# A change to a kernel

A Trainium2 kernel in raw Bass. Each change is traced through the code before it is run; then its result is given, and at the end why.

## The inputs

From the reference program:

~~~python
kernel_name = 'mk_gnn_ffn_d1_gnn_r8_e6b54f'
_drawn_inputs = setup_inputs
def setup_inputs(seed: int=0):
    np.random.seed(seed)
    _w = jnp.asarray
    def _rec_inputs():
        import jax
        import jax.numpy as jnp
        _gk = jax.random.key(seed)
        x = -0.0006008 + 1.001 * jax.random.normal(jax.random.fold_in(_gk, 1), (6250, 256), jnp.float32)
        src = jax.random.randint(jax.random.fold_in(_gk, 2), (100000,), 0, 6250, jnp.int32)
        dst = jax.random.randint(jax.random.fold_in(_gk, 3), (100000,), 0, 6250, jnp.int32)
        _o = jnp.argsort(dst, stable=True)
        src = src[_o]
        dst = dst[_o]
        return (x, src, dst)
    x, src, dst = _rec_inputs()
    def _L0_gnn_setup():
        import jax, jax.numpy as jnp
        import numpy as np
        N_NODES = 1250
        N_EDGES = 40000
        D_IN = 256
        D_OUT = 256
        key = jax.random.key(seed)
        k1, k2, k3, k4 = jax.random.split(key, 4)
        x = jax.random.normal(k1, (N_NODES, D_IN), dtype=jnp.float32)
        edge_index = jax.random.randint(k2, (2, N_EDGES), 0, N_NODES, dtype=jnp.int64)
        weight = jax.random.normal(k3, (2 * D_IN, D_OUT), dtype=jnp.float32) / np.sqrt(2 * D_IN)
        bias = jax.random.normal(k4, (D_OUT,), dtype=jnp.float32)
        return {'x': x, 'edge_index': edge_index, 'weight': weight, 'bias': bias}
    _L0_gnn_all = _L0_gnn_setup()
    _L0_gnn_in = {k: v for k, v in _L0_gnn_all.items() if k in ('weight', 'bias')}
    del _L0_gnn_all
    def _L0_ffn_setup():
        import math
        import jax, jax.numpy as jnp
        import numpy as np
        CAPACITY_FACTOR = 1.25
        key = jax.random.key(seed)
        ks = jax.random.split(key, 5)
        B, L, D, F, E = (8, 1024, 256, 1024, 8)
        h = jax.random.normal(ks[0], (B, L, D), dtype=jnp.float32)
        gate_w = jax.random.normal(ks[1], (D, E), dtype=jnp.float32) * 0.02
        gate_b = jnp.zeros((E,), dtype=jnp.float32)
        w1 = jax.random.normal(ks[2], (E, D, F), dtype=jnp.float32) * (1.0 / math.sqrt(D))
        b1 = jnp.zeros((E, F), dtype=jnp.float32)
        w2 = jax.random.normal(ks[3], (E, F, D), dtype=jnp.float32) * (1.0 / math.sqrt(F))
        b2 = jnp.zeros((E, D), dtype=jnp.float32)
        return {'h': h, 'gate_w': gate_w, 'gate_b': gate_b, 'w1': w1, 'b1': b1, 'w2': w2, 'b2': b2}
    _L0_ffn_all = _L0_ffn_setup()
    _L0_ffn_in = {k: v for k, v in _L0_ffn_all.items() if k in ('gate_w', 'gate_b', 'w1', 'b1', 'w2', 'b2')}
    del _L0_ffn_all
    return {'x': x, 'src': src, 'dst': dst, 'L0_gnn_weight': _L0_gnn_in['weight'], 'L0_gnn_bias': _L0_gnn_in['bias'], 'L0_ffn_gate_w': _L0_ffn_in['gate_w'], 'L0_ffn_gate_b': _L0_ffn_in['gate_b'], 'L0_ffn_w1': _L0_ffn_in['w1'], 'L0_ffn_b1': _L0_ffn_in['b1'], 'L0_ffn_w2': _L0_ffn_in['w2'], 'L0_ffn_b2': _L0_ffn_in['b2']}
def setup_inputs(seed=0):
    import zlib
    import numpy as np
    out = dict(_drawn_inputs(seed))
    spreads = {'L0_ffn_gate_b': (0.0, 0.1), 'L0_ffn_b1': (0.0, 0.8), 'L0_ffn_b2': (0.0, 0.8)}
    factors = {}
    for name, (base, spread) in spreads.items():
        noise = np.random.default_rng([zlib.crc32(name.encode()), seed]).standard_normal(out[name].shape)
        drawn = base * np.exp(spread * noise) if base else spread * noise
        out[name] = jnp.asarray(drawn.astype(out[name].dtype))
    for name, factor in factors.items():
        out[name] = (out[name] * factor).astype(out[name].dtype)
    return out
~~~

## The kernel

This version passes the check below. Parts that the changes do not touch are left out, as marked.

~~~python
import numpy as np
import concourse.bass as bass
from concourse import mybir
from contextlib import ExitStack
FP32 = mybir.dt.float32
BF16 = mybir.dt.bfloat16
I32 = mybir.dt.int32
I16 = mybir.dt.int16
ALU = mybir.AluOpType
ACT = mybir.ActivationFunctionType
AX = mybir.AxisListType.X
P = 128
N = 6250
D = 256
E_EDGES = 100000
NB = -(-N // P)
LAST = N - (NB - 1) * P
TQ = 4
QE = TQ * P
QH = 98
NQ = 2 * QH
QS = 4
# ... lines 23 to 28 stand in the diff
ROWSA = (FULLQ - QH) // 16 * 16
NG = NB // XG
EX = 8
# ... lines 32 to 36 left out
SLOTS = CH * P
ROW = 260
C_OFF, C_RSTD, C_GATE, C_NODE = D, D + 1, D + 2, D + 3
EPS = 1e-5
AW = D + 1
TRIPS = NQ // QS
C0 = EX + 1
TABW = 2 * TRIPS + 6
# ... lines 45 to 53 left out
def gnn_moe_layer(nc, x, src, dst, gnn_w, gnn_b, gate_w, gate_b, w1, b1, w2, b2, out):
    ds = bass.ds
    xn_d = nc.dram_tensor("xn_d", (N, D), FP32, kind="Internal").ap()
# ... lines 57 to 59 left out
    with ctx:
        def sb(name, shape, dt):
            return ctx.enter_context(nc.sbuf_tensor(name, shape, dt))
        def pb(name, shape):
            return ctx.enter_context(nc.psum_tensor(name, shape, FP32))
        def sem(name):
            return ctx.enter_context(nc.semaphore(name))
        w1_sb = sb("w1_sb", [P, KD, EX * F], FP32)
# ... lines 68 to 75 stand in the diff
        tri = sb("tri", [P, P], BF16)
        ones = sb("ones", [P, P], BF16)
        lane = sb("lane", [P, P], BF16)
        block0 = sb("block0", [P, NB], FP32)
        node_id = sb("node_id", [P, NB], FP32)
# ... lines 81 to 84 left out
        off1 = sb("off1", [P, NB], FP32)
        rstd1 = sb("rstd1", [P, NB], FP32)
        gw_sb = sb("gw_sb", [P, 2 * KD, D], FP32)
        gb_sb = sb("gb_sb", [P, D], FP32)
# ... lines 89 to 99 stand in the diff
        xb = sb("xb", [P, D], FP32)
        cat = sb("cat", [P, 2 * D], FP32)
        cat_t = sb("cat_t", [P, 2 * KD, P], FP32)
        row = sb("row", [P, ROW], FP32)
        slot = sb("slot", [P, 1], I32)
# ... lines 105 to 116 left out
        sent = sb("sent", [P, ROW], FP32)
        xl = sb("xl", [P, D], FP32)
        w1_flat = w1_sb[:, :, :].rearrange("p k f -> p (k f)")
        w2_flat = w2_sb[:, :, :].rearrange("p j f -> p (j f)")
        def carve(flat, at, n):
            return flat[:, at:at + n]
        XW = XG * D
        xin = [carve(w1_flat, g * XW, XW) for g in range(NG)]
        at = NG * XW
# ... lines 126 to 130 left out
        at = 0
        dst_i = carve(w2_flat, at, 2 * QE).bitcast(I32)
        src_i = carve(w2_flat, at + 2 * QE, 2 * QE).bitcast(I32)
        dst_f = carve(w2_flat, at + 4 * QE, 2 * QE)
        src_f = carve(w2_flat, at + 6 * QE, 2 * QE)
# ... lines 136 to 144 stand in the diff
        ps_y = pb("ps_y", [P, 512])
        ps_h = pb("ps_h", [P, 512])
        ps_t = pb("ps_t", [P, JF, P])
# ... lines 148 to 152 left out
        pool_step = sem("pool_step")
        pool_turn = sem("pool_turn")
# ... lines 155 to 166 left out
        xn_out = sem("xn_out")
        stage_f = sem("stage_f")
        edges_t = sem("edges_t")
# ... lines 170 to 175 stand in the diff
        gathered = [sem(f"gathered{s}") for s in range(2 * TQ)]
# ... lines 177 to 183 stand in the diff
        xb_in = sem("xb_in")
        xb_free = sem("xb_free")
        cat_ready = sem("cat_ready")
# ... lines 187 to 229 left out
        def _(sp):
            def load_x(g):
                blocks = XG if g < NG - 1 else XG - 1
                pieces = ((0, 4), (4, XG)) if g == 0 else ((0, blocks),)
                for lo, hi in pieces:
                    sp.dma_start(xin[g][:, lo * D:hi * D].rearrange("p (b d) -> p b d", d=D),
                                 x[ds((g * XG + lo) * P, (hi - lo) * P), :].rearrange("(b p) d -> p b d", p=P)
                                 ).then_inc(xin_rest if lo else xin_in[g], 16)
# ... lines 238 to 241 left out
            def store_xn(g):
# ... lines 243 to 245 left out
                if g == NG - 1:
                    for lo, hi in ((0, LASTA), (LASTA, LAST)):
                        sp.dma_start(xn_d[(NB - 1) * P + lo:(NB - 1) * P + hi, :],
                                     xin[g][lo:hi, (XG - 1) * D:XG * D]).then_inc(xn_out, 16)
            load_x(0)
            sp.wait_ge(stage_clear, 2)
            for dram, staged in ((dst, dst_i), (src, src_i)):
                sp.dma_start(staged[0:QH, 0:QE],
                             dram[0:QH * QE].rearrange("(p e) -> p e", e=QE)).then_inc(stage_in, 16)
                sp.dma_start(staged[0:ROWSA, QE:2 * QE],
                             dram[QH * QE:(QH + ROWSA) * QE].rearrange("(p e) -> p e", e=QE)).then_inc(stage_in, 16)
# ... lines 257 to 286 left out
            last, end, t_reg = (sp.alloc_register(n) for n in ("last_node_slot", "chunk_end", "slot"))
# ... lines 288 to 306 left out
            def load_ys(u, kept=False):
                sp.load(code, ctab[0:1, ds(u, 1), :])
                first = sp.snap(code[0], min_val=0, max_val=EX * SLOTS)
# ... lines 310 to 326 left out
            def trip(t, node=True, chunk=True, known=None, rows=P, next_known=None, next_rows=P, next_node=True,
# ... lines 328 to 340 left out
                if chunk:
                    sp.wait_ge(xc_ready, u + 1)
                    sp.sem_inc(sp_turn, 1)
                    next_rows_in(t, u, prev)
                    load_ys(u)
            sp.wait_ge(qtab_ready, 2)
            sp.wait_ge(x1_out, 16)
            sp.sem_inc(sp_turn, 1)
# ... lines 349 to 351 left out
            with sp.Fori(0, EX - 1) as t:
                trip(t, chunk=False, weights=True)
                sp.wait_ge(disp_out, 16 * (t + 1))
                sp.sem_inc(sp_turn, 1)
# ... lines 356 to 360 left out
            with sp.Fori(0, PAIRS) as u:
# ... lines 362 to 366 left out
                sp.sem_inc(sp_turn, 1)
# ... lines 368 to 382 left out
            sp.sem_inc(sp_turn, 1)
# ... lines 384 to 389 left out
            sp.sem_inc(sp_turn, 1)
        @block.gpsimd
        def _(pool):
            pool.memset(xin[NG - 1][:, (XG - 1) * D:XG * D], 0.0).then_inc(stage_clear, 1)
            pool.wait_ge(stage_clear, 2)
            for dram, staged in ((dst, dst_i), (src, src_i)):
                pool.dma_start(staged[ROWSA:ROWSA + 1, QE:2 * QE],
                               dram[(QH + ROWSA) * QE:FULLQ * QE].rearrange("(p e) -> p e", p=1)).then_inc(tail_in, 16)
                pool.dma_start(staged[FULLQ - QH:FULLQ - QH + 1, QE:QE + TAIL],
                               dram[FULLQ * QE:E_EDGES].rearrange("(p e) -> p e", p=1)).then_inc(tail_in, 16)
# ... lines 400 to 405 left out
            pool.memset(ring[:, :, D:AW], 1.0).then_inc(pool_step, 1)
            pool.wait_ge(pool_step, 1)
# ... lines 408 to 417 left out
            pool.memset(sm[:, :], 0.0)
            pool.memset(row[:, :], 0.0)
# ... lines 420 to 425 stand in the diff
            pool.iota(rev[:, :], [[-1, EX]], base=EX, channel_multiplier=0, allow_small_or_imprecise_dtypes=True)
            pool.iota(rev9[:, :], [[-1, EX]], base=EX + RV, channel_multiplier=0,
                      allow_small_or_imprecise_dtypes=True)
            pool.iota(tabs[0][:, 0:2 * TABW], [[1, 2 * TABW]], base=0, channel_multiplier=0,
# ... lines 430 to 432 left out
            pool.tensor_copy(dst_f[0:QH, :], dst_i[0:QH, :])
            pool.tensor_copy(src_f[0:QH, :], src_i[0:QH, :]).then_inc(stage_f, 1)
            for view, dram in ((gb_sb[:, :], gnn_b.rearrange("(a n) -> a n", a=1).to_broadcast((P, D))),
                               (gateb_sb[:, :], gate_b.rearrange("(a n) -> a n", a=1).to_broadcast((P, EX))),
# ... lines 437 to 444 stand in the diff
                pool.wait_ge(ring_free, (t * QS + k) * TQ + j + 1)
                pool.sem_inc(pool_turn, 1)
                pool.indirect_dma_start(
                    ring[:, (k % 2) * TQ + j, 0:D], None, xn_d[:, :],
                    bass.IndirectOffsetOnAxis(ap=idx[:, k * TQ + j:k * TQ + j + 1], axis=0)
                ).then_inc(gathered[(k % 2) * TQ + j], 16)
            def dispatch(t, rows=P, fill=False):
                pool.wait_ge(x1_out, 16)
                if fill:
                    pool.sem_inc(pool_turn, 1)
                    pool.wait_ge(fill_out, 16 * (t + 1))
                    pool.sem_inc(pool_turn, 1)
                pool.wait_ge(row_ready, t + 1)
                pool.sem_inc(pool_turn, 1)
# ... lines 459 to 461 left out
            def results(t):
                pool.wait_ge(res_ready, late_slot(t) + 1)
                pool.sem_inc(pool_turn, 1)
# ... lines 465 to 472 left out
            def replay(r):
                s, use = r % NRB, r // NRB
                pool.wait_ge(replay_in[s], 16 * (use + 1))
                pool.sem_inc(pool_turn, 1)
# ... lines 477 to 484 left out
            def quad(t, k):
                for j in range(TQ):
                    gather(t, k, j)
# ... lines 488 to 506 left out
            pool.wait_ge(ring_free, 2 * TQ + NQ * TQ)
# ... lines 508 to 521 left out
            pool.sem_inc(pool_turn, 1)
# ... lines 523 to 531 left out
        def _(act):
# ... lines 533 to 538 left out
            def rstd_start(first, groups):
                lo, hi = first * XG, (first + groups) * XG
                act.wait_ge(var1_ready, first + groups)
# ... lines 542 to 548 stand in the diff
                                   ps[:, 0:TQ, 0:QH], ACT.Copy).then_inc(edges_copied, 1)
            act.wait_ge(edges_t, 5)
            act.activation(b1_t[:, :], ps_a[:, 0, 0:EX * JF], ACT.Copy).then_inc(edges_copied, 1)
            for g in range(NG):
                act.wait_ge(rstd_ready, g // 2 + 1)
                for b in range(XA):
                    c = g * XG + b
                    last = act.activation(xin[g][:, b * D:(b + 1) * D], xin[g][:, b * D:(b + 1) * D], ACT.Identity,
                                          scale=rstd1[:, c:c + 1], bias=off1[:, c:c + 1])
                last.then_inc(xn_act, 1)
                if g % 2 and g + 1 < NG:
                    rstd_start(g + 1, min(2, NG - g - 1))
# ... lines 561 to 566 stand in the diff
            code = [act.alloc_register(n) for n in ("chunk_row", "chunk_expert")]
            last, end, t_reg = (act.alloc_register(n) for n in ("last_node_slot", "chunk_end", "slot"))
            def prepare_node(t, known=None):
                if known is None:
                    act.load([blk], ntab[0:1, ds(t, 1)])
# ... lines 572 to 576 left out
                act.activation(cat[:, D:2 * D], acc[:, ds(known * AW, D)], ACT.Identity, scale=sm[:, 21:22]
                               ).then_inc(cat_ready, 1)
            def late_trip(t, node=True, prev=True, next_node=True, next_known=None):
                u = late_slot(t)
                c = u + 1
                if prev:
                    act.wait_ge(xl_ps, t + 1)
                    act.activation(cat_t[:, 0:KD, :], ps_a[:, 0:KD, :], ACT.Copy).then_inc(xlt_ready, 1)
                    exponent(t)
                    out_bias(c)
                if node:
                    act.wait_ge(cat_ps, t + 1)
                    act.activation(cat_t[:, :, :], ps_a[:, :, :], ACT.Copy).then_inc(catt_ready, 1)
# ... lines 590 to 593 left out
                act.activation(xc_t, ps_t[:, 0:KD, :], ACT.Copy).then_inc(xct_ready, 1)
# ... lines 595 to 613 left out
            def exponent(t):
# ... lines 615 to 619 left out
                act.activation(sent[:, :], row[:, :], ACT.Copy).then_inc(exp_ready, 1)
# ... lines 621 to 634 left out
            def hidden(c, h, ps=ps_h):
                act.wait_ge(hid_ps, 2 * c - 1 + h)
                act.activation(hid[:, h * 512:(h + 1) * 512], ps[:, :], ACT.Copy).then_inc(hid_ready, 1)
# ... lines 638 to 650 left out
            def trip(t, up=None, next_known=None):
                act.wait_ge(xl_ps, t + 1)
                act.activation(cat_t[:, 0:KD, :], ps_a[:, 0:KD, :], ACT.Copy).then_inc(xlt_ready, 1)
# ... lines 654 to 660 left out
                act.activation(cat_t[:, :, :], ps_a[:, :, :], ACT.Copy).then_inc(catt_ready, 1)
                if up is not None:
                    act.wait_ge(xc_ps, c)
                    act.activation(xc_t, ps_t[:, 0:KD, :], ACT.Copy).then_inc(xct_ready, 1)
# ... lines 665 to 667 left out
                act.wait_ge(ring_free, (t * QS + 2) * TQ + 2 * TQ)
# ... lines 669 to 698 left out
            with act.While(lambda: act.snap(t_reg) < act.snap(end)):
                late_trip(act.snap(t_reg, min_val=TRIPS, max_val=NSLOTS - 1), node=False, prev=False)
                act.reg_add(t_reg, t_reg, 1)
            out_bias(act.snap(t_reg) - LATE + 1)
        @block.tensor
        def _(pe):
# ... lines 705 to 717 stand in the diff
                    last.then_inc(edges_t, 1)
            pe.wait_ge(b1_in, 16)
# ... lines 720 to 766 stand in the diff
                c = u + 1
                def load_expert():
# ... lines 769 to 776 stand in the diff
                        last_ = pe.transpose(ps_a[:, k, :], cat[:, k * P:(k + 1) * P], ident[:, :])
                    last_.then_inc(cat_ps, 1)
# ... lines 779 to 783 left out
                def linear(h):
# ... lines 785 to 791 left out
                def up(h):
# ... lines 793 to 796 left out
                    to = ps_q[0] if h and not quads else ps_h
# ... lines 798 to 822 left out
                def gate():
# ... lines 824 to 833 left out
                def steps(*parts_):
                    def run():
                        for on, f, *args in parts_:
# ... lines 837 to 855 stand in the diff
                if quads:
                    for k in range(QS):
                        quad(t, k, plan[k])
                else:
                    steps((prev, gate), (node, cat_transposes), (chunk, load_expert), (node, linear, 0),
# ... lines 861 to 867 stand in the diff
            with pe.Fori(0, PAIRS) as u:
                trip(u * 2 + C0, u, up_half=True)
                trip(u * 2 + (C0 + 1), u, down_half=True)
            pe.load([last], ends[0:1, 0:1])
# ... lines 872 to 878 left out
            pe.load([end], ends[0:1, 1:2])
            with pe.While(lambda: pe.snap(t_reg) < pe.snap(end)):
                trip(pe.snap(t_reg, min_val=TRIPS, max_val=NSLOTS - 1), quads=False, node=False, prev=False)
# ... lines 882 to 891 stand in the diff
                dve.tensor_reduce(qmm[0:QH, 0:2], rows, AX, ALU.min)
                dve.tensor_reduce(qmm[0:QH, 2:4], rows, AX, ALU.max)
                dve.drain()
# ... lines 895 to 909 stand in the diff
                dve.drain()
                dve.tensor_reduce(ta[:, 0:TRIPS], ps_b[0:1, 0:NQ].rearrange("o (u k) -> o u k", k=QS), AX, ALU.min)
# ... lines 912 to 942 left out
                dve.tensor_copy(ends[:, 0:1], last_f[:, :]).then_inc(qtab_ready, 1)
# ... lines 944 to 950 left out
            def stats(g):
# ... lines 952 to 960 left out
                for b in range(XG):
                    last = dve.bn_aggr(mv1[:, o + 2 * b:o + 2 * b + 2], bn1[:, b * 6:(b + 1) * 6])
                last.then_inc(var1_ready, 1)
                dve.drain()
            def rstds(first, groups):
                lo, hi = first * XG, (first + groups) * XG
                var, mean, r, tmp = mv1[:, 2 * lo + 1:2 * hi:2], mv1[:, 2 * lo:2 * hi:2], nt1[:, lo:hi], ln1[:, lo:hi]
                dve.wait_ge(ln1_ready, first // 2 + 1)
# ... lines 969 to 976 left out
                dve.scalar_tensor_tensor(out=off1[:, lo:hi], in0=mean, scalar=-1.0, in1=rstd1[:, lo:hi],
                                         op0=ALU.mult, op1=ALU.mult).then_inc(rstd_ready, 1)
# ... lines 979 to 985 left out
            dve.memset(src_i[ROWSA:QH, QE:2 * QE], 0).then_inc(stage_clear, 1)
# ... lines 987 to 990 left out
            rstds(0, 2)
            for g in range(NG):
# ... lines 993 to 1050 stand in the diff
                    return dve.snap(blk, min_val=0, max_val=NB - 2)
                return known
            def prepare_node(t, known=None):
# ... lines 1054 to 1059 left out
            def chains(*steps):
                steps = [list(c) for c in steps if c]
# ... lines 1062 to 1069 left out
            def finish_row(t):
# ... lines 1071 to 1085 left out
                def s4():
                    dve.tensor_tensor(slot[:, :], sm[:, 23:24], sm[:, 24:25], ALU.add).then_inc(row_ready, 1)
                return [s0, s1, s2, s3, s4]
            def new_row(t, known):
                def s0():
# ... lines 1091 to 1093 left out
                    dve.scalar_tensor_tensor(out=row[:, 0:D], in0=ps_a[:, 0:KD, :].rearrange("p k d -> p (k d)"),
                                             scalar=sm[:, 6:7], in1=xb[:, :],
                                             op0=ALU.mult, op1=ALU.add).then_inc(xb_free, 1)
                    dve.tensor_copy(row[:, C_NODE:C_NODE + 1], node_id[:, ds(known, 1)])
                def s1():
                    dve.tensor_tensor(row[:, 0:D], row[:, 0:D], gb_sb[:, :], ALU.add).then_inc(x1_ready, 1)
# ... lines 1100 to 1119 left out
            def route(t):
# ... lines 1121 to 1124 left out
                def s1():
                    dve.tensor_reduce(sm[:, 16:17], g8[:, 0, :], AX, ALU.min).then_inc(logit_ready, 1)
# ... lines 1127 to 1131 left out
                def s4():
                    dve.tensor_scalar(hot[:, :], rev9[:, :], sm[:, 25:26], valid[:, ds(t, 1)],
                                      ALU.is_equal, ALU.mult).then_inc(hot_ready, 1)
                    dve.tensor_scalar(sm[:, 19:20], sm[:, 25:26], valid[:, ds(t, 1)], None, ALU.mult)
                return [s0, s1, s2, s3, s4]
            def choose(u, whole=True):
                least = float(P) if whole else 1.0
                have, cand, hit, take, full = (g8[0:1, r, :] for r in (4, 5, 4, 7, 7))
# ... lines 1140 to 1166 left out
                def s8():
                    dve.sem_inc(code_ready, 1)
                return [s0] + ([top_up] if whole else []) + [s1, s2, s3, s4, s5, s6, s7, s8]
            def result(u, t=None):
                c = u + 1
                y, keep, lim = b2_b, cat[:, 0:D], cat[:, D:2 * D]
                def s0():
# ... lines 1174 to 1177 left out
                    dve.scalar_tensor_tensor(out=y[:, :], in0=ps_y[:, 0:D], scalar=ys[:, C_GATE:C_GATE + 1],
                                             in1=b2_b[:, :], op0=ALU.mult, op1=ALU.add).then_inc(y_read, 1)
# ... lines 1180 to 1191 left out
                def s7():
                    dve.sem_inc(res_ready, 1)
# ... lines 1194 to 1206 left out
            def late_trip(t, known=None, node=True, prev=True, next_node=True, next_known=None):
# ... lines 1208 to 1211 left out
                chains(result(u, t if node else None), finish_row(t) if prev else [])
                chains(new_row(t, known) if node else [])
                if node:
                    dve.drain()
# ... lines 1216 to 1226 stand in the diff
                trip(t, pick=-1)
            with dve.Fori(0, PAIRS) as u:
# ... lines 1229 to 1236 stand in the diff
            with dve.While(lambda: dve.snap(t_reg) + 1 < dve.snap(last)):
                late_trip(dve.snap(t_reg, min_val=TRIPS, max_val=TABW - 4))
                dve.reg_add(t_reg, t_reg, 1)
            late_trip(dve.snap(t_reg, min_val=TRIPS, max_val=TABW - 4), next_known=NB - 1)
# ... lines 1241 to 1284 left out
~~~

## The check

Each version is built for the chip and then run in the instruction-level simulator with its race detector on. The run must end, and the outputs must be finite and agree with the reference within bounds. A version can fail by a data race, a semaphore race, a deadlock, NaN or inf, wrong values, a read of memory that it has not written, or a refusal by the build. The simulator fills memory that was never written with NaN and refuses most reads of bytes that still belong to an earlier tile.

## Change 1, to the kernel above

~~~diff
--- before.py
+++ after.py
@@ -23,6 +23,8 @@
 FULLQ = E_EDGES // QE
 TAIL = E_EDGES - FULLQ * QE
 PAD_DST = 16383
+GN = 32
+GB = P // GN
 XG = 7
 XA = 6
 LASTA = LAST // 16 * 16
@@ -68,8 +70,8 @@
         w2_sb = sb("w2_sb", [P, JF, EX * D], FP32)
         acc = sb("acc", [P, NB * AW], FP32)
         ring = sb("ring", [P, 2 * TQ, AW], FP32)
-        dst_t = sb("dst_t", [P, NQ + 3, TQ], I16)
-        src_t = sb("src_t", [P, NQ + 3, TQ], I16)
+        dst_t = sb("dst_t", [P, NQ + 1, TQ], I16)
+        src_t = sb("src_t", [P, NQ + 2, TQ], I16)
         idx = sb("idx", [P, QS * TQ], I32)
         sel = sb("sel", [P, 2, TQ, P], FP32)
         ident = sb("ident", [P, P], FP32)
@@ -89,11 +91,12 @@
         gatew_sb = sb("gatew_sb", [P, KD, EX], FP32)
         gateb_sb = sb("gateb_sb", [P, EX], FP32)
         b1_t = sb("b1_t", [P, EX * JF], FP32)
-        qtab = sb("qtab", [1, NQ + QS, 2], I16)
+        qtab = sb("qtab", [1, NQ + 1, 2], I16)
+        mask = sb("mask", [P, 2, GB], FP32)
         ntab = sb("ntab", [1, TABW], I16)
         valid = sb("valid", [P, TABW], FP32)
         ctab = sb("ctab", [1, NSLOTS, 2], I16)
-        ends = sb("ends", [1, 2], I16)
+        ends = sb("ends", [1, 3], I16)
         last_f = sb("last_f", [1, 1], FP32)
         seen = sb("seen", [P, EX], FP32)
         taken = sb("taken", [1, EX], FP32)
@@ -136,9 +139,17 @@
         at -= 2 * QE
         qmm = carve(w2_flat, at + 10 * QE, 4)
         qmi = carve(w2_flat, at + 10 * QE + 8, 4).bitcast(I32)
-        qmf = carve(w2_flat, at + 10 * QE + 16, 4)
-        tabs = [carve(w2_flat, at + 10 * QE + 32 + i * 2 * TABW, 2 * TABW)[0:1, :] for i in range(4)]
-        one_row = carve(w2_flat, at + 10 * QE + 32 + 8 * TABW, P)[0:1, :]
+        qmf = carve(w2_flat, at + 10 * QE + 16, 6)
+        qgi = carve(w2_flat, at + 10 * QE + 24, 4).bitcast(I32)
+        qsi = carve(w2_flat, at + 10 * QE + 28, 2).bitcast(I32)
+        qvi = carve(w2_flat, at + 10 * QE + 30, 2).bitcast(I32)
+        qlo = carve(w2_flat, at + 10 * QE + 32, 2)
+        qb = carve(w2_flat, at + 10 * QE + 34, 4)
+        qfirst = carve(w2_flat, at + 10 * QE + 38, 2)
+        qsf = carve(w2_flat, at + 10 * QE + 40, 2)
+        vmax = carve(w2_flat, at + 10 * QE + 42, 1)[0:1, :]
+        tabs = [carve(w2_flat, at + 10 * QE + 48 + i * 2 * TABW, 2 * TABW)[0:1, :] for i in range(4)]
+        one_row = carve(w2_flat, at + 10 * QE + 48 + 8 * TABW, P)[0:1, :]
         ps_q = [pb(f"ps_q{i}", [P, 512]) for i in range(2)]
         ps_a = pb("ps_a", [P, 4, P])
         ps_b = pb("ps_b", [P, 512])
@@ -170,6 +181,13 @@
         edges_copied = sem("edges_copied")
         qblocks = sem("qblocks")
         qrow = sem("qrow")
+        qbase = sem("qbase")
+        dst_folded = sem("dst_folded")
+        extra_idx = sem("extra_idx")
+        extra_in = sem("extra_in")
+        extra_sel = sem("extra_sel")
+        extra_visit = sem("extra_visit")
+        extra_added = sem("extra_added")
         qtab_ready = sem("qtab_ready")
         weights_in = sem("weights_in")
         idx_ready = sem("idx_ready")
@@ -177,7 +195,6 @@
         ring_free = sem("ring_free")
         sel_ready = sem("sel_ready")
         visit_done = sem("visit_done")
-        acc_done = sem("acc_done")
         vrow = sem("vrow")
         valid_ps = sem("valid_ps")
         valid_ready = sem("valid_ready")
@@ -420,6 +437,12 @@
             pool.memset(hid[:, 0:C_NODE], 0.0)
             pool.memset(hid[:, C_NODE:C_NODE + 1], float(FAR)).then_inc(filler, 1)
             pool.memset(xb[:, :], 0.0)
+            pool.memset(mask[:, 0, :], 1.0)
+            pool.memset(mask[:, 1, :], 0.0).then_inc(pool_step, 1)
+            pool.wait_ge(pool_step, 2)
+            for g in range(1, GB):
+                pool.memset(mask[0:g * GN, 0, g:g + 1], 0.0)
+                pool.memset(mask[0:g * GN, 1, g:g + 1], 1.0)
             pool.iota(lane[:, :], [[1, P]], base=0, channel_multiplier=0, allow_small_or_imprecise_dtypes=True)
             pool.iota(block0[:, :], [[P, NB]], base=0, channel_multiplier=0, allow_small_or_imprecise_dtypes=True)
             pool.iota(node_id[:, :], [[P, NB]], base=0, channel_multiplier=1, allow_small_or_imprecise_dtypes=True)
@@ -437,8 +460,33 @@
                                (gw_sb[:, :, :], gnn_w.rearrange("(k p) n -> p k n", p=P)),
                                (gatew_sb[:, :, :], gate_w.rearrange("(k p) n -> p k n", p=P))):
                 pool.dma_start(view, dram).then_inc(const_in, 16)
+            pool.wait_ge(qbase, 1)
+            for h in range(2):
+                low = dst_i.bitcast(FP32)[0:QH, h * QE:(h + 1) * QE]
+                full = dst_f[0:QH, h * QE:(h + 1) * QE]
+                pool.tensor_scalar(low, dst_i[0:QH, h * QE:(h + 1) * QE], qlo[0:QH, h:h + 1], float(-P),
+                                   ALU.is_lt, ALU.mult)
+                pool.tensor_scalar(full, full, qfirst[0:QH, h:h + 1], None, ALU.subtract).then_inc(pool_step, 1)
+                pool.wait_ge(pool_step, 3 + h)
+                pool.tensor_tensor(full, full, low, ALU.add).then_inc(dst_folded, 1)
             pool.wait_ge(xn_out, 16 * (NG + 2))
             last, end, t_reg = (pool.alloc_register(n) for n in ("last_node_slot", "chunk_end", "slot"))
+            def extra_windows():
+                v, v_end = (pool.alloc_register(m) for m in ("window", "window_end"))
+                pool.wait_ge(qtab_ready, 1)
+                pool.sem_inc(pool_turn, 1)
+                pool.load([v_end], ends[0:1, 2:3])
+                pool.reg_mov(v, 1)
+                with pool.While(lambda: pool.snap(v) < pool.snap(v_end)):
+                    with pool.Fori(0, NQ) as q:
+                        pool.wait_ge(extra_idx, q + 1)
+                        pool.sem_inc(pool_turn, 1)
+                        for j in range(TQ):
+                            pool.indirect_dma_start(
+                                ring[:, j, 0:D], None, xn_d[:, :],
+                                bass.IndirectOffsetOnAxis(ap=idx[:, j:j + 1], axis=0)).then_inc(extra_in, 16)
+                    pool.reg_mov(v, v_end)
+            extra_windows()
             def gather(t, k, j):
                 if j == 0 and k % 2 == 0:
                     pool.wait_ge(idx_ready, t * 2 + (k // 2 + 1))
@@ -542,7 +590,7 @@
                 rsqrt_start(nt1[:, lo:hi], mv1[:, 2 * lo + 1:2 * hi:2], ln1[:, lo:hi], eps_t[:, :]
                             ).then_inc(ln1_ready, 1)
             rstd_start(0, 2)
-            for m, to in enumerate((dst_t, src_t)):
+            for m, to in enumerate((src_t, dst_t)):
                 for h, ps in enumerate((ps_a, ps_t)):
                     act.wait_ge(edges_t, 2 * m + h + 1)
                     act.activation(to[:, h * QH:(h + 1) * QH, :].rearrange("p q j -> p j q"),
@@ -561,6 +609,19 @@
             def gather_rows(t, half):
                 act.activation(idx[:, half * 2 * TQ:(half + 1) * 2 * TQ].rearrange("p (q j) -> p q j", j=TQ),
                                src_t[:, ds(t * QS + half * 2, 2), :], ACT.Copy).then_inc(idx_ready, 1)
+            def extra_windows():
+                v, v_end = (act.alloc_register(m) for m in ("window", "window_end"))
+                act.wait_ge(qtab_ready, 1)
+                act.load([v_end], ends[0:1, 2:3])
+                act.reg_mov(v, 1)
+                with act.While(lambda: act.snap(v) < act.snap(v_end)):
+                    with act.Fori(0, NQ) as q:
+                        act.wait_ge(extra_added, q + 1)
+                        act.activation(idx[:, 0:TQ].rearrange("p (q j) -> p q j", j=TQ), src_t[:, ds(q, 1), :], ACT.Copy
+                                       ).then_inc(extra_idx, 1)
+                    act.wait_ge(extra_added, NQ + 1)
+                    act.reg_mov(v, v_end)
+            extra_windows()
             gather_rows(0, 0)
             act.wait_ge(valid_ready, 1)
             blk = act.alloc_register("node_block")
@@ -705,13 +766,14 @@
             pe.sem_inc(ring_free, 2 * TQ)
             pe.sem_inc(xl_ps, 1)
             pe.sem_inc(y_ready, 1)
-            pe.sem_inc(visit_done, 2)
+            pe.sem_inc(visit_done, 1)
             pe.wait_ge(consts, 1)
             pe.wait_ge(stage_f, 1)
-            for m, staged in enumerate((dst_f, src_f)):
+            for m, staged in enumerate((src_f, dst_f)):
                 for h, ps in enumerate((ps_a, ps_t)):
                     if m:
                         pe.wait_ge(edges_copied, h + 1)
+                        pe.wait_ge(dst_folded, h + 1)
                     for j in range(TQ):
                         last = pe.transpose(ps[:, j, 0:QH], staged[0:QH, h * QE + j * P:h * QE + (j + 1) * P],
                                             ident[0:QH, 0:QH])
@@ -720,47 +782,48 @@
             pe.wait_ge(edges_copied, 3)
             pe.transpose(ps_a[:, 0, 0:EX * JF], b1_r, ident[0:EX * JF, 0:EX * JF]).then_inc(edges_t, 1)
             pe.wait_ge(qblocks, 1)
-            for m in range(4):
-                last = pe.matmul(ps_b[0:1, m * QH:(m + 1) * QH], qmf[0:QH, m:m + 1], ident[0:QH, 0:QH],
+            for m in range(6):
+                to = ps_b[0:1, m * QH:(m + 1) * QH] if m < 4 else ps_h[0:1, (m - 4) * QH:(m - 3) * QH]
+                last = pe.matmul(to, qmf[0:QH, m:m + 1], ident[0:QH, 0:QH],
                                  start=True, stop=True)
             last.then_inc(qrow, 1)
             pe.wait_ge(vrow, 1)
             pe.matmul(ps_b[:, 0:TABW], one_row[:, 0:P], tabs[3][:, 0:TABW], start=True, stop=True
                       ).then_inc(valid_ps, 1)
-            n = pe.alloc_register("visits")
-            b = pe.alloc_register("visit_block")
-            pe.reg_mov(n, 0)
-            ends_of = [pe.alloc_register("first_block"), pe.alloc_register("last_block")]
             code = [pe.alloc_register(m) for m in ("chunk_row", "chunk_expert")]
             last, end, t_reg = (pe.alloc_register(m) for m in ("last_node_slot", "chunk_end", "slot"))
             pe.wait_ge(qtab_ready, 2)
-            def visit(t, k, s, final, between=()):
-                ps = ps_q[s]
+            def extra_windows():
+                v, v_end, i = (pe.alloc_register(m) for m in ("window", "window_end", "extra"))
+                pe.load([v_end], ends[0:1, 2:3])
+                pe.reg_mov(v, 1)
+                pe.reg_mov(i, 1)
+                with pe.While(lambda: pe.snap(v) < pe.snap(v_end)):
+                    with pe.Fori(0, NQ) as q:
+                        pe.reg_mov(v, 1)
+                        with pe.While(lambda: pe.snap(v) < pe.snap(v_end)):
+                            pe.wait_ge(extra_sel, pe.snap(i))
+                            pe.wait_ge(extra_in, 16 * TQ * (q + 1))
+                            for j in range(TQ):
+                                mm = pe.matmul(ps_q[0][:, 0:AW], sel[:, 0, j, :], ring[:, j, 0:AW],
+                                               start=(j == 0), stop=(j == TQ - 1))
+                            mm.then_inc(extra_visit, 1)
+                            pe.reg_add(i, i, 1)
+                            pe.reg_add(v, v, 1)
+            extra_windows()
+            def quad(t, k, between):
+                ps = ps_q[k % 2]
+                pe.wait_ge(sel_ready, t * QS + k + 1)
                 for j in range(TQ):
                     pe.wait_ge(gathered[(k % 2) * TQ + j], 16 * (2 * t + k // 2 + 1))
-                    mm = pe.matmul(ps[:, 0:AW], sel[:, s, j, :], ring[:, (k % 2) * TQ + j, 0:AW],
+                    mm = pe.matmul(ps[:, 0:AW], sel[:, k % 2, j, :], ring[:, (k % 2) * TQ + j, 0:AW],
                                    start=(j == 0), stop=(j == TQ - 1), skip_group_check=True)
-                    if final:
-                        mm.then_inc(ring_free, 1)
+                    mm.then_inc(ring_free, 1)
                     if j == TQ - 1:
-                        if final:
-                            mm = pe.matmul(ps[:, AW + 1:AW + 2], ones[:, :], ones[:, 0:1], start=True, stop=True,
-                                           skip_group_check=True)
-                        mm.then_inc(visit_done, 1)
+                        pe.matmul(ps[:, AW + 1:AW + 2], ones[:, :], ones[:, 0:1], start=True, stop=True,
+                                  skip_group_check=True).then_inc(visit_done, 1)
                     if j < len(between):
                         between[j]()
-            def quad(t, k, between):
-                pe.reg_mov(b, ends_of[0])
-                with pe.While(lambda: pe.snap(b) < pe.snap(ends_of[1])):
-                    pe.wait_ge(sel_ready, pe.snap(n) + 2)
-                    pe.wait_ge(acc_done, pe.snap(n) + 2)
-                    visit(t, k, (k + 1) % 2, False)
-                    pe.reg_add(n, n, 1)
-                    pe.reg_add(b, b, 1)
-                pe.wait_ge(sel_ready, pe.snap(n) + 1)
-                pe.wait_ge(acc_done, pe.snap(n) + 1)
-                visit(t, k, k % 2, True, between)
-                pe.reg_add(n, n, 1)
             def trip(t, u=None, quads=True, node=True, prev=True, up_half=False, down_half=False, rows=P):
                 chunk = not quads
                 u = late_slot(t) if u is None else u
@@ -769,8 +832,6 @@
                     pe.load(code, ctab[0:1, ds(u, 1), :])
                 def expert():
                     return pe.snap(code[1], min_val=0, max_val=EX - 1)
-                def load_quad(k):
-                    pe.load(ends_of, qtab[0:1, ds(t * QS + k, 1), :])
                 def cat_transposes():
                     pe.wait_ge(cat_ready, t + 1)
                     for k in range(2 * KD):
@@ -837,19 +898,19 @@
                             if on:
                                 f(*args)
                     return run
-                plan = [[steps((prev, gate), (up_half, load_expert), (quads, load_quad, 1)),
+                plan = [[steps((prev, gate), (up_half, load_expert)),
                          steps((node, cat_transposes)),
                          steps((up_half, xc_transposes)),
                          steps((node, linear, 0))],
-                        [steps((node, linear, 1), (quads, load_quad, 2)),
+                        [steps((node, linear, 1)),
                          steps((prev, counts)),
                          steps(),
                          steps((up_half, up, 0), (down_half, down, (0, 1, 2, 3)))],
-                        [steps((quads, load_quad, 3)),
+                        [steps(),
                          steps(),
                          steps((up_half, hid_transposes, 0)),
                          steps((up_half, up, 1), (down_half, down, (4, 5, 6, 7)))],
-                        [steps((quads, load_quad, 4)),
+                        [steps(),
                          steps((up_half, hid_transposes, 1)),
                          steps(),
                          steps((node, xl_transposes))]]
@@ -861,7 +922,6 @@
                           (node, linear, 1), (prev, counts), (chunk, xc_transposes), (chunk, up, 0), (chunk, up, 1),
                           (chunk, hid_transposes, 0), (chunk, hid_transposes, 1), (chunk, down, (0, 1, 2, 3)),
                           (node, xl_transposes), (chunk, down, (4, 5, 6, 7)))()
-            pe.load(ends_of, qtab[0:1, 0:1, :])
             with pe.Fori(0, C0) as t:
                 trip(t)
             pe.wait_ge(weights_in, 16 * EX * (KD + JF // 4))
@@ -882,10 +942,10 @@
                 pe.reg_add(t_reg, t_reg, 1)
         @block.vector
         def _(dve):
-            dve.sem_inc(acc_done, 1)
+            dve.sem_inc(extra_added, 1)
             def edge_lists():
-                dve.memset(src_t[:, NQ:NQ + 3, :], 0)
-                dve.memset(dst_t[:, NQ:NQ + 3, :], PAD_DST)
+                dve.memset(src_t[:, NQ:NQ + 2, :], 0)
+                dve.memset(dst_t[:, NQ:NQ + 1, :], PAD_DST)
                 dve.memset(ps_q[1][:, 0:AW], 0.0)
                 dve.wait_ge(stage_f, 1)
                 rows = dst_f[0:QH, :].rearrange("p (h e) -> p h e", h=2)
@@ -895,15 +955,35 @@
                 dve.tensor_scalar(qmm[0:QH, :], qmm[0:QH, :], float(N - 1), None, ALU.min)
                 dve.drain()
                 dve.tensor_copy(qmi[0:QH, :], qmm[0:QH, :])
-                dve.drain()
-                dve.tensor_scalar(qmi[0:QH, :], qmi[0:QH, :], 7, None, ALU.logical_shift_right)
-                dve.drain()
-                dve.tensor_copy(qmf[0:QH, :], qmi[0:QH, :]).then_inc(qblocks, 1)
+                dve.tensor_scalar(dst_i[0:QH, :], dst_i[0:QH, :], P - 1, None, ALU.bitwise_and)
+                dve.drain()
+                dve.tensor_scalar(qgi[0:QH, :], qmi[0:QH, :], 7, None, ALU.logical_shift_right)
+                dve.tensor_scalar(qsi[0:QH, :], qmi[0:QH, 0:2], P - GN, None, ALU.bitwise_and)
+                dve.drain()
+                dve.tensor_scalar(qfirst[0:QH, :], qgi[0:QH, 0:2], float(P), None, ALU.mult)
+                dve.tensor_copy(qlo[0:QH, :], qsi[0:QH, :])
+                dve.drain().then_inc(qbase, 1)
+            def quad_windows():
+                dve.tensor_copy(qb[0:QH, :], qgi[0:QH, :])
+                dve.tensor_tensor(qsf[0:QH, :], qfirst[0:QH, :], qlo[0:QH, :], ALU.add)
+                dve.drain()
+                dve.tensor_copy(qmf[0:QH, 0:2], qb[0:QH, 0:2])
+                dve.tensor_tensor(qmf[0:QH, 2:4], qb[0:QH, 2:4], qb[0:QH, 0:2], ALU.is_gt)
+                dve.tensor_tensor(qvi[0:QH, :], qmm[0:QH, 2:4], qsf[0:QH, :], ALU.subtract)
+                dve.drain()
+                dve.tensor_scalar(qvi[0:QH, :], qvi[0:QH, :], 7, None, ALU.logical_shift_right)
+                dve.scalar_tensor_tensor(out=qmf[0:QH, 2:4], in0=qlo[0:QH, :], scalar=1.0 / GN, in1=qmf[0:QH, 2:4],
+                                         op0=ALU.mult, op1=ALU.mult)
+                dve.drain()
+                dve.tensor_copy(qmf[0:QH, 4:6], qvi[0:QH, :]).then_inc(qblocks, 1)
             def quad_table():
                 dve.wait_ge(qrow, 1)
-                dve.memset(qtab[0:1, NQ:NQ + QS, :], 0)
+                dve.memset(qtab[0:1, NQ:NQ + 1, :], 0)
+                dve.tensor_reduce(vmax, ps_h[0:1, 0:NQ], AX, ALU.max)
                 dve.tensor_copy(qtab[0:1, 0:NQ, :].rearrange("o q m -> o m q"),
-                                ps_b[0:1, 0:4 * QH].rearrange("o (m q) -> o m q", m=2)).then_inc(qtab_ready, 1)
+                                ps_b[0:1, 0:4 * QH].rearrange("o (m q) -> o m q", m=2))
+                dve.drain()
+                dve.tensor_scalar(ends[:, 2:3], vmax, 1.0, None, ALU.add).then_inc(qtab_ready, 1)
             def slot_tables():
                 count, ta, tb, tc = tabs
                 dve.memset(ta[:, :], float(NB))
@@ -993,58 +1073,75 @@
                 normal(g)
                 if g + 2 < NG:
                     stats(g + 2)
+                if g == 1:
+                    quad_windows()
                 if g % 2 and g + 1 < NG:
                     rstds(g + 1, min(2, NG - g - 1))
-                if g == 0:
+                if g == 3:
                     quad_table()
             dve.drain()
             dve.wait_ge(consts, 1)
             dve.wait_ge(edges_copied, 5)
-            def select(q, s, b):
-                dve.scalar_tensor_tensor(
+            def selection(q, s, window):
+                return dve.scalar_tensor_tensor(
                     out=sel[:, s, :, :], in0=lane[:, :].rearrange("p (j m) -> p j m", j=1).to_broadcast((P, TQ, P)),
-                    scalar=block0[:, ds(b, 1)],
+                    scalar=block0[:, ds(window, 1)],
                     in1=dst_t[:, ds(q, 1), :].rearrange("p q j -> p (q j)").rearrange("p (j m) -> p j m", m=1)
                     .to_broadcast((P, TQ, P)),
-                    op0=ALU.add, op1=ALU.is_equal).then_inc(sel_ready, 1)
-            def add(s, b):
+                    op0=ALU.add, op1=ALU.is_equal)
+            def add_part(sums, part, b, first):
                 to = acc[:, ds(b * AW, AW)]
-                dve.tensor_tensor(to, to, ps_q[s][:, 0:AW], ALU.add).then_inc(acc_done, 1)
-            n = dve.alloc_register("visits")
-            b = dve.alloc_register("visit_block")
-            pending = dve.alloc_register("pending_block")
-            ends_of = [[dve.alloc_register(f"first_block{i}"), dve.alloc_register(f"last_block{i}")] for i in range(2)]
-            dve.reg_mov(n, 0)
-            dve.reg_mov(pending, 0)
+                dve.scalar_tensor_tensor(out=to, in0=sums[:, 0:AW], scalar=mask[:, part, ds(first, 1)], in1=to,
+                                         op0=ALU.mult, op1=ALU.add)
             slot_tables()
             dve.drain()
+            pending = [[dve.alloc_register(f"first_block{i}"), dve.alloc_register(f"first_group{i}")] for i in range(2)]
             blk = dve.alloc_register("node_block")
             last, end, t_reg = (dve.alloc_register(m) for m in ("last_node_slot", "chunk_end", "slot"))
+            def extra_windows():
+                v, v_end, i, b = (dve.alloc_register(m) for m in ("window", "window_end", "extra", "window_block"))
+                first, group = pending[0]
+                dve.load([v_end], ends[0:1, 2:3])
+                dve.reg_mov(v, 1)
+                dve.reg_mov(i, 1)
+                with dve.While(lambda: dve.snap(v) < dve.snap(v_end)):
+                    with dve.Fori(0, NQ) as q:
+                        dve.load(pending[0], qtab[0:1, ds(q, 1), :])
+                        dve.reg_mov(v, 1)
+                        with dve.While(lambda: dve.snap(v) < dve.snap(v_end)):
+                            visits = dve.snap(i)
+                            selection(q, 0, dve.snap(v, min_val=0, max_val=NB - 1)).then_inc(extra_sel, 1)
+                            dve.wait_ge(extra_visit, visits)
+                            dve.tensor_copy(sent[:, 0:AW], ps_q[0][:, 0:AW])
+                            dve.drain()
+                            for part in range(2):
+                                dve.reg_add(b, first, v)
+                                dve.reg_add(b, b, part)
+                                with dve.While(lambda: dve.snap(b) < NB):
+                                    add_part(sent, part, dve.snap(b, min_val=0, max_val=NB - 1),
+                                             dve.snap(group, min_val=0, max_val=GB - 1))
+                                    dve.reg_add(b, b, NB)
+                            dve.drain()
+                            dve.reg_add(i, i, 1)
+                            dve.reg_add(v, v, 1)
+                        dve.drain().then_inc(extra_added, 1)
+            def add(s):
+                first, group = pending[s]
+                b = dve.snap(first, min_val=0, max_val=NB - 1)
+                add_part(ps_q[s], 0, b, dve.snap(group, min_val=0, max_val=GB - 1))
+                with dve.While(lambda: dve.snap(group) > 0):
+                    add_part(ps_q[s], 1, dve.snap(dve.snap(first) + 1, min_val=0, max_val=NB - 1),
+                             dve.snap(group, min_val=0, max_val=GB - 1))
+                    dve.reg_mov(group, 0)
             def turn(t, k):
-                lo, hi = ends_of[k % 2]
-                dve.reg_mov(b, lo)
-                with dve.While(lambda: dve.snap(b) < dve.snap(hi)):
-                    to = dve.snap(b, min_val=0, max_val=NB - 1)
-                    q = dve.snap(t * QS + k, min_val=0, max_val=NQ)
-                    dve.drain()
-                    if k == 0:
-                        dve.wait_ge(cat_ready, t + 1)
-                    dve.wait_ge(visit_done, dve.snap(n) + 2)
-                    select(q, (k + 1) % 2, to)
-                    add((k + 1) % 2, dve.snap(pending, min_val=0, max_val=NB - 1))
-                    dve.reg_mov(pending, b)
-                    dve.reg_add(n, n, 1)
-                    dve.reg_add(b, b, 1)
+                s = (k + 1) % 2
                 dve.drain()
                 if k == 0:
                     dve.wait_ge(cat_ready, t + 1)
-                dve.wait_ge(visit_done, dve.snap(n) + 2)
-                select(dve.snap(t * QS + k + 1, min_val=0, max_val=NQ), (k + 1) % 2,
-                       dve.snap(ends_of[(k + 1) % 2][1], min_val=0, max_val=NB - 1))
-                add((k + 1) % 2, dve.snap(pending, min_val=0, max_val=NB - 1))
-                dve.reg_mov(pending, b)
-                dve.reg_add(n, n, 1)
-                dve.load(ends_of[k % 2], qtab[0:1, ds(t * QS + k + 2, 1), :])
+                dve.wait_ge(visit_done, t * QS + k + 1)
+                add(s)
+                selection(dve.snap(t * QS + k + 1, min_val=0, max_val=NQ), s, 0).then_inc(sel_ready, 1)
+                dve.load(pending[s], qtab[0:1, ds(t * QS + k + 1, 1), :])
             def block_of(t, known):
                 if known is None:
                     dve.load([blk], ntab[0:1, ds(t, 1)])
@@ -1216,11 +1313,13 @@
                     chains(normalise_row(t))
                     if next_node:
                         chains(prepare_node(t + 1, next_known))
+            extra_windows()
             dve.wait_ge(const_in, 16 * 4)
             chains(prepare_node(0))
-            for i in range(2):
-                dve.load(ends_of[i], qtab[0:1, i:i + 1, :])
-            select(dve.snap(n), 0, dve.snap(ends_of[0][1], min_val=0, max_val=NB - 1))
+            dve.reg_mov(pending[1][0], 0)
+            dve.reg_mov(pending[1][1], 0)
+            dve.load(pending[0], qtab[0:1, 0:1, :])
+            selection(0, 0, 0).then_inc(sel_ready, 1)
             with dve.Fori(0, EX) as t:
                 trip(t)
             with dve.Fori(EX, C0) as t:
@@ -1229,8 +1328,8 @@
                 trip(u * 2 + C0, take=u)
                 trip(u * 2 + (C0 + 1), pick=u)
             dve.drain()
-            dve.wait_ge(visit_done, dve.snap(n) + 2)
-            add((NQ - 1) % 2, dve.snap(pending, min_val=0, max_val=NB - 1))
+            dve.wait_ge(visit_done, NQ + 1)
+            add((NQ - 1) % 2)
             dve.drain()
             dve.load([last], ends[0:1, 0:1])
             dve.reg_mov(t_reg, TRIPS)
~~~

### Trace

1. Hunks in diff order.
- Constants `GN = 32`, `GB = 4`.
- `dst_t` shrinks to NQ+1 and `src_t` to NQ+2; `qtab` to NQ+1; `mask` is new; `ends` grows to 3.
- Carves `qgi`, `qsi`, `qvi`, `qlo`, `qb`, `qfirst`, `qsf`, `vmax` are new; `tabs` and `one_row` move by 16 floats.
- Seven semaphores are added and `acc_done` goes.
- Pool: mask memsets, folding of `dst_f`, `extra_windows`.
- ACT: copy order becomes src then dst, plus `extra_windows`.
- PE: transpose order with a `dst_folded` wait, six `qmf` matmuls (two into `ps_h`), one visit per quad.
- DVE: `quad_windows`, a later `quad_table`, `selection`, `add`, `turn`, and the prologue and epilogue.

2. Carves, relative to at+10*QE: qmm 0-4, qmi 8-12, qmf 16-22, qgi 24-28, qsi 28-30, qvi 30-32, qlo 32-34, qb 34-38, qfirst 38-40, qsf 40-42, vmax 42, tabs from 48. None overlap. SBUF per partition: dst_t -16 B, src_t -8 B, qtab -12 B, mask +32 B, ends +2 B, so about -2 B net before padding.

3. Shrunk tables. The largest index of `selection` and of the `pending` load is t*QS+k+1 = 48*4+3+1 = 196 = NQ, inside NQ+1. `gather_rows(49, 0)` reads 196 and 197, inside `src_t` of NQ+2; half 1 of t=48 reads 194 and 195. A half 1 of t=49 would read 198 and 199, and 199 was already outside the old NQ+3. The DVE memsets cover columns 196-197 of src_t and 196 of dst_t.

4. Folding arithmetic. Let b be the first block, s = min & 96, r = dst - 128b. Since dst is sorted, r >= s. For r < 128 the low bits are r, not below s, so the value stays r. For 128 <= r < 128+s the low bits are below s and the value becomes r-128. So window 0 holds every node from 128b+s to 128b+s+127. The mask part 0 of group g is one on lanes >= 32g, and part 1 is one on lanes < 32g. Part 0 goes to b and part 1 to b+1, which matches. If max and min share a block, `is_gt` gives 0, the group is 0 and mask column 0 is all ones.

5. Does padding match a lane? For q=195, FULLQ = 195 and 160 edges are real. Pad 16383 & 127 = 127 is never below s <= 96, so the value is 16383 - 6144 = 10239, which fits int16 and no lane equals it. `qmm` is clamped to 6249, block 48; the start is near 6240, also block 48, so the group is 0 and b+1 = 49 is never used.

6. Extra windows. 512 edges span about 32 nodes at 16 edges per node, far below 128. `qvi` is (max-start)>>7 = 0, `vmax` = 0, `ends[2]` = 1. Pool, ACT, PE and DVE each set v=1 and test 1 < 1, so no body runs. `ends[2]` is written with `.then_inc(qtab_ready, 1)`; Pool and ACT wait for 1 and PE for 2. DVE reads it after `slot_tables(); dve.drain()`.

7. Who touches `dst_i` and `dst_f`? Pool copies both and raises `stage_f`; DVE waits for it, reduces `dst_f`, drains, ands `dst_i`, drains, and the last drain raises `qbase`. The Trainium skill says in its PSUM page that an increment on a drain is a valid completion signal. Pool then writes `low` over the same elements it reads and subtracts on `full`, with waits 3 and 4 on `pool_step` before each sum. The printed increments are 1 (ring), 2 (mask), 3, 4. Whether omitted Pool lines also raise that semaphore cannot be seen. PE reads `dst_f` only after `dst_folded` h+1.

8. Is there a cycle at the start? Where `edge_lists()` is called is among the omitted lines. If called before the g loop, then qbase leads to Pool, PE dst transposes and ACT copies with no dependence on a DVE step of the g loop. `rstds(0, 2)` needs `ln1_ready`, which ACT gives before the edge copies. `quad_windows` at g=1 raises `qblocks`, PE produces `qrow`, and `quad_table` waits for it at g=3. ACT's transformation of groups 0 to 5 does not depend on `quad_table`, and `qrow` waits for none of the groups; ACT's `extra_windows` wait comes after that loop. Pool's wait on `xn_out` likewise precedes its `qtab_ready` wait. No cycle is visible.

9. Six `qmf` matmuls: m=0-3 fill ps_b 0-391 and m=4,5 fill ps_h 0-195. DVE reads after `qrow`, on the last matmul. The skill's TensorE page says matmuls finish in program order. The next write to ps_h follows `qtab_ready` 2. `qmf` columns 0-5 are all written, with drains between dependent steps.

10. Main loop, first turns. `sel_ready` is 1 from `selection(0, 0, 0)` and `visit_done` is 1. Turn(0,0): s=1, wait 1, add ps_q[1] (memset zeros) with pending (0,0) to block 0 after `cat_ready` 1; selection(1) into slot 1, sel_ready 2; pending[1] = qtab[1]. PE quad 0 waits for 1, uses slot 0 and raises visit_done to 2. Turn(0,1): s=0, wait 2, add quad 0 with pending[0] = qtab[0], select quad 2, load qtab[2].

11. Middle, t=20, k=2: s=1, wait visit_done 83, so quads 0-81 are done; it adds quad 81 from ps_q[1] and selects 83 into slot 1. Last: turn(48,3) waits 196, adds quad 194, loads qtab[196] into pending[0]. The epilogue waits NQ+1 = 197 = 1+196 and adds slot 1, pending qtab[195]. All counts close.

12. Removing `acc_done`: may PE overwrite ps_q[s] while the add reads it? PE waits `sel_ready`, raised by `selection`, now after both add parts on DVE, whose queue is strict FIFO by the skill's TensorE page. The old order needed `acc_done` because select came first. Two adds into one acc block are in different turns with `dve.drain()` between; the two parts of one turn write b and b+1.

13. Does a node read acc too early? Before, the non-last block of quad 4t+3 was added inside turn(t,3); now the whole quad waits for turn(t+1,0), after the preparation of node t+1. This matters only if the slot table lets slot t+1 take blocks finished by quad 4t+3. The table comes from first blocks, `ps_b[0:1, 0:NQ]` reduced by min, but its shift is in omitted lines. The old last block was already pending over that point, so a table relying on quad 4t+3 would have been unsafe at an exact block boundary. That suggests, without proving, a table that keeps a trip of distance.

14. `mask` is written by Pool before the iotas and before the `tensor_copy` that raises `stage_f`, which DVE waits for. Its pointer scalar is fp32 in SBUF, the add has one PSUM input, and masked products are finite. In `While(group > 0)` the first block is at most 47, so the bound on first+1 holds.

15. Weighing: no printed line yields a failure. The riskiest new access is the add without `acc_done`, closed by `selection(...).then_inc(sel_ready, 1)` standing after `add(s)`. The remaining doubts are the slot-table shift (wrong values) and omitted `pool_step` increments. The forecast is a pass.

Verdict before the run: it passes the check (chance of passing: 77 in 100).

### Result

The version passed the check. It also gave the right result on a Trainium2 chip.

## Why change 1 passed

A near version failed with a data race:

~~~text
RaceCondition: Single-core race (core 0)
WRITE(mask) without proper synchronization with prior op WRITE(mask) which is Pool instruction #31, but this WRITE is only synchronized with Pool instructions through #16.
Prior Instruction I-812 :  PL Memset out=[dt.float32@mask_set:[[8, 128], [1, 4]]] mode=Const constant=1065353216 
Current Instruction I-814 :  PL Memset out=[dt.float32@mask_set+1:[[8, 32], [1, 1]]] mode=Const constant=0 
~~~

From that version to this one (the hunks that bear on the fault; 6 others are left out):

~~~diff
--- before.py
+++ after.py
@@ -439,5 +439,6 @@
             pool.memset(xb[:, :], 0.0)
             pool.memset(mask[:, 0, :], 1.0)
-            pool.memset(mask[:, 1, :], 0.0)
+            pool.memset(mask[:, 1, :], 0.0).then_inc(pool_step, 1)
+            pool.wait_ge(pool_step, 2)
             for g in range(1, GB):
                 pool.memset(mask[0:g * GN, 0, g:g + 1], 0.0)
~~~

The place where the near version broke is the building of `mask` on Pool. `pool.memset(mask[:, 0, :], 1.0)` covers 128 partitions and four columns. The loop then zeroes parts of it, starting with `mask[0:g * GN, 0, g:g + 1]` at g = 1, which is 32 partitions of column 1.

The near version had no wait between them, and its message names exactly this pair: the `[[8, 128], [1, 4]]` memset with constant 1065353216 (1.0), then `mask_set+1` `[[8, 32], [1, 1]]` with constant 0. The deciding rule comes from the message: the later overlapping write needs a wait that covers the earlier one, or an explicit drain. The Trainium skill's GPSIMD page gives the general ground, that consecutive Pool instructions are not a barrier between the Q7 cores, though its own case is a read of partitions that a different core wrote.

Here the second full memset carries `.then_inc(pool_step, 1)`, and `pool.wait_ge(pool_step, 2)` follows. The ring memset supplied 1. The first memset is covered too, since each core finishes its share of one instruction before starting the next. The loop memsets write disjoint cells, so they need no wait among themselves.

Both flagged memsets start at partition 0, so the same cores write the same partitions. Whether the near version would go wrong on a chip was not run.

The trace in hindsight. The forecast was right. Steps 10 to 12 decided it by closing the visit counts and the removed `acc_done`. The reasons are incomplete, though: step 14 takes `mask` as written before its readers and never asks whether its own overlapping Pool memsets are ordered, and step 7 quotes "2 (mask)" only as a count. Step 8 rested on the unprinted call of `edge_lists()`, step 13 on the unprinted slot-table shift ("suggests, without proving"), and step 7 left other `pool_step` increments open. The pass settles these for the test's inputs in the simulator. The `extra_windows` bodies did not run, because `ends` holds 1.

To carry over. When a Pool memset fills a buffer and later Pool memsets overwrite part of it, check for a semaphore increment on the fill or on a later Pool memset and a wait before the first overlapping write, counting earlier increments of that semaphore, or for an explicit drain between them.
